# A change to a kernel

A Trainium2 kernel in raw Bass. Each change is traced through the code before it is run; then its result is given, and at the end why.

## The inputs

From the reference program:

~~~python
kernel_name = 'mk_perceiver_d2_seqx_r8_9d4441'
~~~

The reference program's inputs, by name, type and shape:

~~~text
x: float32 [128, 32, 128]
ctx_1024: float32 [128, 257, 128]
L0_xattn_Wk: float32 [128, 128]
L0_xattn_Wv: float32 [128, 128]
L0_xattn_bv: float32 [128]
L0_xattn_Wq: float32 [128, 128]
L0_xattn_bq: float32 [128]
L0_xattn_Wo: float32 [128, 128]
L0_xattn_bo: float32 [128]
L0_attn_Wq: float32 [128, 128]
L0_attn_bq: float32 [128]
L0_attn_Wk: float32 [128, 128]
L0_attn_bk: float32 [128]
L0_attn_Wv: float32 [128, 128]
L0_attn_bv: float32 [128]
L0_attn_Wpos: float32 [128, 128]
L0_attn_Wf: float32 [128, 128]
L0_attn_bf: float32 [128]
L0_attn_u: float32 [16, 8]
L0_attn_v: float32 [16, 8]
L0_attn_gamma: float32 [128]
L0_attn_beta: float32 [128]
L0_ffn_Wg: float32 [128, 8]
L0_ffn_alpha: float32 [8]
L0_ffn_ln_w: float32 [8, 128]
L0_ffn_ln_b: float32 [8, 128]
L0_ffn_fc1_w: float32 [8, 128, 512]
L0_ffn_fc1_b: float32 [8, 512]
L0_ffn_fc2_w: float32 [8, 512, 128]
L0_ffn_fc2_b: float32 [8, 128]
L1_xattn_Wq: float32 [128, 128]
L1_xattn_Wk: float32 [128, 128]
L1_xattn_Wv: float32 [128, 128]
L1_xattn_Wo: float32 [128, 128]
L1_xattn_bo: float32 [128]
L1_attn_w_q: float32 [128, 128]
L1_attn_w_k: float32 [128, 32]
L1_attn_w_v: float32 [128, 32]
L1_attn_w_o: float32 [128, 128]
L1_attn_norm_w: float32 [128]
L1_ffn_router_w: float32 [8, 128]
L1_ffn_w1: float32 [8, 128, 512]
L1_ffn_w2: float32 [8, 512, 128]
~~~

## The kernel

This version passes the check below. Parts that the changes do not touch are left out, as marked.

~~~python
from contextlib import ExitStack
import numpy as np
import concourse.bass as bass
from concourse import mybir
from concourse.alu_op_type import AluOpType as ALU
F32 = mybir.dt.float32
I32 = mybir.dt.int32
U32 = mybir.dt.uint32
ACT = mybir.ActivationFunctionType
AX = mybir.AxisListType
DS = bass.ds
P = 128
# ... lines 13 to 17 left out
HALF = TILES // 2
# ... lines 19 to 22 left out
E, F, FC = 8, 512, 4
# ... lines 24 to 77 left out
class Tile:
    def __init__(self, step, p, stage, halves=HALF, unroll=2):
        self.half, self.par, self.unroll = step + (p - stage) // unroll, (p - stage) % unroll, unroll
        self.two = self.par % 2
        self.known = isinstance(step, int)
        self.live = not self.known or 0 <= self.half < halves
# ... lines 84 to 86 left out
    def cols(self, width=P):
        return DS(self.n * width, width) if not self.known else slice(self.n * width, (self.n + 1) * width)
# ... lines 89 to 92 left out
    def past(self, back=1):
        return not self.known or self.n >= back
    def unit(self, u, back=0, each=16):
        return self.n * each + u + 1 - back
    def past_unit(self, u, back, each=16):
        return not self.known or self.n * each + u >= back
    def before(self, back=1, each=1):
        return (self.n + 1 - back) * each
def over_tiles(eng, stages, work, halves=HALF, unroll=2):
    if unroll > 2:
        halves = halves * 2 // unroll
    lag = -(-stages // unroll)
    first = lag + 1
    for step in range(first):
        for p in range(unroll):
            work(lambda s, a=step, b=p: Tile(a, b, s, halves, unroll))
    with eng.Fori(first, halves) as step:
        for p in range(unroll):
            work(lambda s, a=step, b=p: Tile(a, b, s, halves, unroll))
    for step in range(halves, halves + lag):
        for p in range(unroll):
            work(lambda s, a=step, b=p: Tile(a, b, s, halves, unroll))
class Tail:
# ... lines 116 to 146 left out
    def pool_all(self, pool):
# ... lines 148 to 153 left out
        for out, a, b in self.forms:
            for dst, x, y, op in ((f, mv[:, :, 1], a, ALU.mult), (f, f, b, ALU.add), (out[:, :], f, C_POW, ALU.pow)):
                if step:
                    pool.wait_ge(self.pool_step, step)
                nc.gpsimd.tensor_tensor(dst, x, const(y), op).then_inc(self.pool_step, 1)
                step += 1
        nc.gpsimd.tensor_tensor(m.MEAN[:, :], mv[:, :, 0], const(C_ONES), ALU.mult).then_inc(self.pool_step, 1)
    def pool(self, pool, t):
# ... lines 162 to 167 left out
        for out, a, b in self.forms:
            r = self.rstd[:, 0:1]
            for n, (dst, x, y, op) in enumerate(((r, mv[:, 1:2], a, ALU.mult), (r, r, b, ALU.add),
                                                 (out[:, t.cols(1)], r, C_POW, ALU.pow))):
                nc.gpsimd.tensor_tensor(dst, x, m.const[:, y:y + 1], op).then_inc(self.pool_step, 1)
# ... lines 173 to 183 left out
def setup_pass(m):
# ... lines 185 to 196 left out
    with nc.Block() as block:
        @block.sync
        def _(sp):
# ... lines 200 to 202 left out
            for dst, src in loads:
                sp.dma_start(dst, src).then_inc(loaded, 16)
# ... lines 205 to 208 left out
        def _(pe):
# ... lines 210 to 216 left out
            for n, (vec, wt, row) in enumerate(bias):
                dst = m.ps[2 + n][:, 0:D]
                if vec:
                    k = m.colidx[vec]
                    mm(dst, m.cols[:, k:k + 1].broadcast_to([D, P]), ws[wt][:, :], start=True, stop=False)
                mm(dst, ones_row, m.rows[0:1, row * D:(row + 1) * D], start=not vec, stop=True).then_inc(folded, 1)
# ... lines 223 to 225 left out
        def _(dve):
# ... lines 227 to 235 left out
            for n, dst in enumerate((m.b0, m.bA, m.bX)):
                nc.vector.tensor_copy(dst[:, :], m.ps[2 + n][:, 0:D]).then_inc(evac, 1)
# ... lines 238 to 248 left out
def cross_one_head(m):
# ... lines 250 to 260 left out
    with ExitStack() as own, nc.Block() as block:
# ... lines 262 to 271 left out
        def bank_read(pe, a, b, read_a, read_b):
            if a.known and not a.live:
# ... lines 274 to 279 left out
        def _(sp):
# ... lines 281 to 287 left out
            over_tiles(sp, 2, work)
        @block.tensor
        def _(pe):
# ... lines 291 to 354 left out
            over_tiles(pe, STAGES, work)
        @block.scalar
        def _(act):
# ... lines 358 to 407 left out
            over_tiles(act, STAGES, work)
        @block.vector
        def _(dve):
# ... lines 411 to 421 left out
                    nc.vector.tensor_reduce(nmax[:, t.par:t.par + 1], ps[3 + t.par][:, 0:CTX], AX.X, ALU.max,
                                            negate=True).then_inc(s["maxed"], 1)
                t = at(3)
                if t.live:
                    dve.wait_ge(s["pT_ps"], t.nth())
                    if t.past(2):
                        dve.wait_ge(s["o_ps"], t.before(2))
                    nc.vector.tensor_copy(pT[:85, t.par, 2, :], ps[5][:85, 2 * P:3 * P])
                    nc.vector.tensor_copy(pT[:KC, t.par, 0:2, :], ps[5][:KC, 0:2 * P]).then_inc(s["pT"], 1)
                    if t.past(2):
                        dve.wait_ge(s["o"], t.before(2))
                    nc.vector.reciprocal(recip[:, t.par:t.par + 1], total[:, t.par:t.par + 1]).then_inc(s["recip"], 1)
                t = at(6)
                if t.live:
                    dve.wait_ge(s["y_ps"], t.nth())
                    dve.wait_ge(s["xb"], t.nth())
                    nc.vector.tensor_tensor(m.X[:, t.cols()], ps[7][:, 0:D], xb[:, t.par, :],
                                            ALU.add).then_inc(tail.x_new, 1)
                    tail.dve(dve, t)
                t = at(7)
                if t.live:
                    dve.wait_ge(tail.pool_step, t.nth(tail.steps))
                    if t.past(2):
                        dve.wait_ge(s["z2T_ps"], t.before(2))
                    normed(m, z2[:, t.par, :], t, m.RN).then_inc(s["z2"], 1)
            over_tiles(dve, STAGES, work)
        @block.gpsimd
        def _(pool):
            def work(at):
                t = at(4)
                if t.live:
                    if t.past(2):
                        pool.wait_ge(tail.x_new, t.before(2))
                    nc.gpsimd.tensor_tensor(xb[:, t.par, :], m.X[:, t.cols()], m.b0[:, :], ALU.add).then_inc(s["xb"], 1)
                t = at(6)
                if t.live:
                    tail.pool(pool, t)
                t = at(2)
                if t.live:
                    if t.past(2):
                        pool.wait_ge(s["o_ps"], t.before(2))
                    pool.dma_start(ctxN[:, t.par], m.ctxN_dram[DS(t.n, 1)].rearrange(
                        "a p (b c d) -> p (a b) c d", b=B4, c=3)).then_inc(rows_in[t.par], 16)
            over_tiles(pool, STAGES, work)
def relative_scores(m):
    nc, ps = m.nc, m.ps
    done, moved, stored = m.sem("p3_done"), m.sem("p3_moved"), [m.sem(f"p3_stored{n}") for n in range(4)]
    moved_a = m.sem("p3_moved_a")
    with ExitStack() as own, nc.Block() as block:
        rows = own.enter_context(nc.sbuf_tensor("p3_rows", [P, 4, H * LEN], F32))
        @block.tensor
        def _(pe):
            for i in range(LEN):
                if i >= 8:
                    pe.wait_ge(moved_a if i % 2 else moved, (i - 8) // 2 + 1)
                bank = ps[i % 8][:, :].rearrange("p (h j) -> p h j", j=LEN)
                last = nc.tensor.matmul(bank[:, :, 0:i + 1], m.QV[:, i::LEN], m.ptab[:, :, LEN - i:LEN + 1],
                                        start=True, stop=(i == LEN - 1))
                if i < LEN - 1:
                    last = nc.tensor.matmul(bank[:, :, i + 1:LEN], m.QV[:, i + 1::LEN], m.ptab[:, :, 0:LEN - 1 - i],
                                            start=False, stop=True)
                last.then_inc(done, 1)
        @block.vector
        def _(dve):
            for i in range(0, LEN, 2):
                dve.wait_ge(done, i + 1)
                if i >= 4:
                    dve.wait_ge(stored[i % 4], 16 * (i // 4))
                nc.vector.tensor_copy(rows[:, i % 4, :], ps[i % 8][:, :]).then_inc(moved, 1)
        @block.scalar
        def _(act):
            for i in range(1, LEN, 2):
                act.wait_ge(done, i + 1)
                if i >= 4:
                    act.wait_ge(stored[i % 4], 16 * (i // 4))
                nc.scalar.activation(rows[:, i % 4, :], ps[i % 8][:, :], ACT.Copy).then_inc(moved_a, 1)
        @block.sync
        def _(sp):
            for i in range(LEN):
                sp.wait_ge(moved_a if i % 2 else moved, i // 2 + 1)
# ... lines 502 to 507 stand in the diff
        "z", "zT_ps", "zT", "qk_ps", "v_ps", "q", "k", "v", "k_dve", "k_pool", "scores", "summed", "maxed",
        "shifted", "probs", "pT_ps", "pT", "o_ps", "recip", "o", "oT_ps", "oT", "y_ps", "xb", "zres", "ones",
        "experts_in", "b1_ps", "scaled")}
    bd_in = [m.sem(name + "_bd_in_a"), m.sem(name + "_bd_in_b")]
    tail = Tail(m, name, [sinks(m, "z")] + ([sinks(m, "ln")] if relative else []))
    ident = c[:, C_ID:C_ID + P]
    col = lambda n: m.cols[:, m.colidx[n]:m.colidx[n] + 1]
    scale = float(D if relative else HD) ** -0.5
    STAGES = 5
    BY_DVE = 3 if relative else 2
    BY_POOL = B4 - BY_DVE
    with ExitStack() as own, nc.Block() as block:
        sb = lambda n, shape: own.enter_context(nc.sbuf_tensor(name + "_" + n, shape, F32))
        z, qT, kT = (sb(n, [P, 2, P]) for n in ("z", "qT", "kT"))
        zT4 = sb("zT4", [P, 2, B4, H4, LEN])
        k_all = sb("k_all", [P, 2, B4, H, LEN])
        v_all = sb("v_all", [P, 2, B4 * G, H4, HD + 1])
        bd = sb("bd", [P, 2, H * LEN])
        score, prob = sb("score", [P, 2, H * LEN]), sb("prob", [P, 2, H * LEN])
        mx, recip = sb("mx", [P, 2, H]), sb("recip", [P, 2, H])
        pT = sb("pT", [P, 2, G, P])
        o, oT, xb, zres = (sb(n, [P, 2, P]) for n in ("o", "oT", "xb", "zres"))
        wq = m.w["Wq_a" if relative else "w_q"][:, :]
        if relative:
            wk, wv = m.w["Wk_a"][:, :], m.w["Wv_a"][:, :]
        else:
            wk, wv = m.w["w_k"][:, :], m.w["w_v"][:, :]
        wo = m.w["Wf" if relative else "w_o"][:, :]
        rope = c[:, C_ROPE:C_ROPE + LEN].unsqueeze(1).broadcast_to([P, B4, LEN])
        by_seq = lambda ap: ap.rearrange("p (b i) -> p b i", i=LEN)
        by_head = lambda ap: ap.rearrange("p (h j) -> p h j", j=LEN)
        @block.sync
        def _(sp):
            def work(at):
                t = at(2)
                if t.live:
                    if t.past(2):
# ... lines 545 to 557 stand in the diff
                t = at(3)
                if t.live:
                    pe.wait_ge(s["q"], t.nth())
                    pe.wait_ge(s["k_dve"], t.nth(BY_DVE))
                    pe.wait_ge(s["k_pool"], t.nth(BY_POOL))
                    if t.past(2):
                        pe.wait_ge(s["summed"], t.before(2))
                    for b in range(B4):
                        last = nc.tensor.matmul(ps[3 + t.par][b * LEN:(b + 1) * LEN, :],
                                                qT[:, t.par, b * LEN:(b + 1) * LEN], k_all[:, t.par, b],
                                                start=True, stop=True, tile_position=(0, b * LEN))
                    last.then_inc(s["scores"], 1)
                t = at(1)
                if t.live:
                    pe.wait_ge(s["zT"], t.nth())
                    if t.past():
                        pe.wait_ge(s["q"], t.before())
                        pe.wait_ge(s["k"], t.before())
                    nc.tensor.matmul(ps[1][:, 0:P], wq, zT4[:, t.par, :, 0, :], start=True, stop=True)
                    nc.tensor.matmul(ps[1][:, P:2 * P], wk, zT4[:, t.par, :, 0, :], start=True, stop=True).then_inc(s["qk_ps"], 1)
                t = at(4)
                if t.live:
                    pe.wait_ge(s["probs"], t.nth())
                    if t.past():
                        pe.wait_ge(s["pT"], t.before())
                    for g in range(G):
                        last = nc.tensor.transpose(ps[5][:, g * P:(g + 1) * P], prob[:, t.par, g * P:(g + 1) * P], ident)
                    last.then_inc(s["pT_ps"], 1)
                t = at(2)
                if t.live:
                    if t.past():
                        pe.wait_ge(s["v"], t.before(1, H4))
                    for b in range(B4):
                        last = nc.tensor.matmul(ps[2][:, b * D:(b + 1) * D], zT4[:, t.par, b], wv, start=True, stop=True)
                    last.then_inc(s["v_ps"], 1)
                t = at(5)
                if t.live:
                    pe.wait_ge(s["o"], t.nth())
                    if t.past():
                        pe.wait_ge(tail.x_new, t.before())
                    nc.tensor.transpose(ps[7][:, P:2 * P], o[:, t.par, :], ident).then_inc(s["oT_ps"], 1)
                t = at(4)
                if t.live:
                    pe.wait_ge(s["pT"], t.nth())
                    pe.wait_ge(s["v"], t.nth(H4))
                    if t.past():
                        pe.wait_ge(s["o"], t.before())
                    for b in range(B4):
                        for g in range(G):
                            w = H4 * (HD + 1)
                            last = nc.tensor.matmul(ps[6][b * LEN:(b + 1) * LEN, g * w:(g + 1) * w],
                                                    pT[:, t.par, g, b * LEN:(b + 1) * LEN],
                                                    v_all[:, t.par, b * G + g], start=True, stop=True,
                                                    tile_position=(0, b * LEN))
                    last.then_inc(s["o_ps"], 1)
                t = at(5)
                if t.live:
                    pe.wait_ge(s["oT"], t.nth())
                    nc.tensor.matmul(ps[7][:, 0:D], oT[:, t.par, :], wo, start=True, stop=True).then_inc(s["y_ps"], 1)
                t = at(0)
                if t.live:
                    pe.wait_ge(s["z"], t.nth())
                    if t.past():
                        pe.wait_ge(s["zT"], t.before())
                    nc.tensor.transpose(ps[0][:, 0:P], z[:, t.par, :], ident).then_inc(s["zT_ps"], 1)
                t = at(0)
                if relative and t.known and t.n in range(TILES, TILES + E // 2):
                    pe.wait_ge(s["experts_in"], 16 * 6)
                    pe.wait_ge(s["zT"], TILES)
                    for e in range(2 * (t.n - TILES), 2 * (t.n - TILES) + 2):
                        for k in range(e * FC, (e + 1) * FC):
                            last = nc.tensor.matmul(ps[0][:, k:k + 1], m.w1[:, k * P:(k + 1) * P], m.ln_b[:, e:e + 1],
                                                    start=True, stop=True)
                        last.then_inc(s["b1_ps"], 1)
            over_tiles(pe, STAGES, work)
        @block.scalar
        def _(act):
            def work(at):
                t = at(1)
                if t.live and relative:
                    act.wait_ge(s["qk_ps"], t.nth())
                    if t.past(2):
                        act.wait_ge(s["scores"], t.before(2))
                    nc.scalar.activation(qT[:, t.par, :], ps[1][:, 0:P], ACT.Identity,
                                         bias=m.bqu[:, 0:1]).then_inc(s["q"], 1)
                    if t.past(2):
                        act.wait_ge(s["k_dve"], t.before(2, BY_DVE))
                        act.wait_ge(s["k_pool"], t.before(2, BY_POOL))
                    nc.scalar.activation(kT[:, t.par, :], ps[1][:, P:2 * P], ACT.Identity,
                                         bias=col("bk_a")).then_inc(s["k"], 1)
                t = at(4)
                if t.live:
                    act.wait_ge(s["pT_ps"], t.nth())
                    if t.past(2):
                        act.wait_ge(s["o_ps"], t.before(2))
                    nc.scalar.activation(pT[:, t.par], ps[5][:, :].rearrange("p (g n) -> p g n", g=G),
                                         ACT.Copy).then_inc(s["pT"], 1)
                t = at(5)
                if t.live:
                    act.wait_ge(s["oT_ps"], t.nth())
                    if t.past(2):
                        act.wait_ge(s["y_ps"], t.before(2))
                    nc.scalar.activation(oT[:, t.par, :], ps[7][:, P:2 * P], ACT.Copy).then_inc(s["oT"], 1)
                t = at(2)
                if t.live:
                    act.wait_ge(s["v_ps"], t.nth())
                    act.wait_ge(s["ones"], 3)
                    if t.past(2):
                        act.wait_ge(s["o_ps"], t.before(2))
                    for h in range(H4):
                        rows = slice(h * LEN, (h + 1) * LEN)
                        nc.scalar.activation(v_all[rows, t.par, :, h, 0:HD],
                                             ps[2][rows, :].rearrange("p (n h d) -> p n h d", h=H4, d=HD)[:, :, h, :],
                                             ACT.Copy).then_inc(s["v"], 1)
                t = at(0)
                if t.live:
                    act.wait_ge(s["zT_ps"], t.nth())
                    if t.past(2):
                        act.wait_ge(s["v_ps"], t.before(2))
                    four = by_seq(ps[0][:, 0:P]).unsqueeze(2).broadcast_to([P, B4, H4, LEN])
                    if relative:
                        nc.scalar.activation(zT4[:, t.par], four, ACT.Identity, scale=col("gamma"),
                                             bias=col("beta")).then_inc(s["zT"], 1)
                    else:
                        nc.scalar.activation(zT4[:, t.par], four, ACT.Copy,
                                             scale=col("norm_w")).then_inc(s["zT"], 1)
                t = at(3)
                if t.live:
                    act.wait_ge(s["shifted"], t.nth())
                    if t.past(2):
                        act.wait_ge(s["pT_ps"], t.before(2))
                    nc.scalar.activation(prob[:, t.par, :], score[:, t.par, :], ACT.Exp, scale=scale).then_inc(s["probs"], 1)
                t = at(1)
                if relative and t.known and t.n in range(TILES, TILES + E // 2):
                    for e in range(2 * (t.n - TILES), 2 * (t.n - TILES) + 2):
                        act.wait_ge(s["b1_ps"], e + 1)
                        w = m.w1[:, e * F:(e + 1) * F]
                        nc.scalar.activation(w, w, ACT.Copy, scale=m.ln_w[:, e:e + 1]).then_inc(s["scaled"], 1)
            over_tiles(act, STAGES, work)
        @block.vector
        def _(dve):
            def spread(t, b):
                return nc.vector.tensor_tensor(
                    k_all[:, t.par, b], kT[:, t.par, b * LEN:(b + 1) * LEN].unsqueeze(1).broadcast_to([P, H, LEN]),
                    c[:, C_M16:C_M16 + H].unsqueeze(2).broadcast_to([P, H, LEN]), ALU.mult)
            nc.vector.memset(v_all[:, :, :, :, :], 0.0).then_inc(s["ones"], 1)
            dve.wait_ge(s["ones"], 1)
            for par in range(2):
                nc.vector.tensor_copy(v_all[:, par, :, :, HD], c[:, C_M4P:C_M4P + H4].unsqueeze(1).broadcast_to(
                    [P, B4 * G, H4])).then_inc(s["ones"], 1)
            def work(at):
# ... lines 709 to 770 left out
            over_tiles(dve, STAGES, work)
            if relative:
                dve.wait_ge(s["b1_ps"], E)
                nc.vector.tensor_tensor(m.bias[:, :].rearrange("p (e f) -> p e f", e=E)[:, :, D:D + FC],
                                        ps[0][:, 0:E * FC].rearrange("p (e f) -> p e f", f=FC),
                                        m.b1[:, :].rearrange("p (e f) -> p e f", f=FC), ALU.add).then_inc(s["scaled"], 1)
        @block.gpsimd
        def _(pool):
# ... lines 779 to 782 left out
                    if t.past(2):
                        pool.wait_ge(s["scores"], t.before(2))
                    for b in range(BY_DVE, B4):
                        nc.gpsimd.tensor_tensor(
                            k_all[:, t.par, b],
                            kT[:, t.par, b * LEN:(b + 1) * LEN].unsqueeze(1).broadcast_to([P, H, LEN]),
                            c[:, C_M16:C_M16 + H].unsqueeze(2).broadcast_to([P, H, LEN]), ALU.mult).then_inc(s["k_pool"], 1)
                t = at(3)
                if t.live:
                    pool.wait_ge(s["maxed"], t.nth())
                    sc = by_head(score[:, t.par, :])
                    nc.gpsimd.tensor_tensor(sc, sc, mx[:, t.par, :].unsqueeze(2).broadcast_to([P, H, LEN]),
                                            ALU.subtract).then_inc(s["shifted"], 1)
                t = at(6)
                if t.live:
                    tail.pool(pool, t)
                t = at(4)
                if t.live:
                    if t.past(2):
                        pool.wait_ge(tail.x_new, t.before(2))
                    if relative:
                        more = m.bA[:, :]
                    else:
                        pool.wait_ge(s["zres"], t.nth())
                        more = zres[:, t.par, :]
                    nc.gpsimd.tensor_tensor(xb[:, t.par, :], m.X[:, t.cols()], more, ALU.add).then_inc(s["xb"], 1)
            over_tiles(pool, STAGES + 1, work)
def relative_attention(m):
    self_attention(m, "p4", True)
def causal_attention(m):
    self_attention(m, "p8", False)
def cross_many_heads(m):
    nc, ps, c = m.nc, m.ps, m.const
    LAST = 2 * P
    s = {n: m.sem("p6_" + n) for n in (
        "z", "zT_ps", "zT", "q_ps", "q", "k_ps", "k", "v_ps", "v", "scores", "last", "maxed", "shifted", "mT_ps", "mT",
        "p_last", "sT", "probs", "sums_ps", "masked", "halves", "recip", "oT", "y_ps", "xb", "zeroed")}
    ctx_in = [m.sem("p6_ctx_in_a"), m.sem("p6_ctx_in_b")]
    vl_in = [m.sem("p6_vl_in_a"), m.sem("p6_vl_in_b")]
    experts_in = m.sem("p6_experts_in")
    y_in, added = [m.sem("p6_y_in_a"), m.sem("p6_y_in_b")], m.sem("p6_added")
    tail = Tail(m, "p6", [sinks(m, "z"), sinks(m, "rms")])
    ident = c[:, C_ID:C_ID + P]
    ones, second = c[:, C_ONES:C_ONES + P], c[:, C_SECOND:C_SECOND + P]
    s0 = float(D) ** -0.5
    quad = m.quad[:, :].rearrange("p (g n) -> p g n", g=G)
    with ExitStack() as own, nc.Block() as block:
        sb = lambda n, shape: own.enter_context(nc.sbuf_tensor("p6_" + n, shape, F32))
        ctxT = sb("ctxT", [P, 2, B4, CTX])
        z, zT, oT, xb = (sb(n, [P, 2, P]) for n in ("z", "zT", "oT", "xb"))
        q_all = sb("q_all", [P, 2, B4, H4, LEN])
        kT, v, vl = sb("kT", [P, B4, CTX]), sb("v", [P, B4, 2, P]), sb("vl", [P, 2, B4, LEN])
        nm, nmT, p_last = sb("nm", [P, 2, P]), sb("nmT", [P, 2, P]), sb("p_last", [P, B4, P])
        pT = sb("pT", [P, 2, G, 2 * P])
        masked = sb("masked", [P, 2, H4, LEN])
        halves, recip = sb("halves", [P, 2, LEN]), sb("recip", [P, LEN])
        y = sb("y", [P, 2, TOPK * D])
        joined = Tail(m, "p6_joined", [sinks(m, "z")], (sb("bnst", [P, 2, 6]), sb("mv", [P, 2, 2]), sb("rstd", [P, 4])))
        gates = m.gates[:, :, :].rearrange("p t k -> p (t k)")
        results = m.ys_dram[0:TOPK * TOKENS, :].rearrange("(n k) d -> n (k d)", k=TOPK)
        last_values = m.vl_dram.rearrange("(t b) (g e) -> g t b e", b=B4, g=G)
        def seq(t, b, back=0):
            return t.unit(b, back, B4)
        def past(t, b, back):
            return t.past_unit(b, back, B4)
        @block.sync
        def _(sp):
            def work(at):
                t = at(0)
                if t.live:
                    if t.past(2):
                        sp.wait_ge(joined.x_new, t.before(2))
                    sp.dma_start(y[:, t.par, :], results[t.cols(), :]).then_inc(y_in[t.par], 16)
                t = at(2)
                if t.live:
                    if t.past(2):
                        sp.wait_ge(s["v_ps"], t.before(2, B4))
                    sp.dma_start(ctxT[:, t.par], m.ctxT_dram[:, t.cols(B4 * CTX)].rearrange(
                        "d (b k) -> d b k", k=CTX)).then_inc(ctx_in[t.par], 16)
                    if t.past(2):
# ... lines 863 to 872 stand in the diff
            def scores(t, b):
                pe.wait_ge(s["q"], t.nth())
                pe.wait_ge(s["k"], seq(t, b))
                if past(t, b, 2):
                    pe.wait_ge(s["probs"], seq(t, b, 2))
                for g in range(G):
                    rows = slice(32 * g, 32 * g + 32)
                    last = mm(quad[:, g, 0:CTX], q_all[rows, t.par, b], kT[rows, b, :],
                              start=True, stop=True, tile_position=(32 * g, 0))
                last.then_inc(s["scores"], 1)
            def scores_turned(t, b, following):
                pe.wait_ge(s["mT"], seq(t, b))
                if following.live:
                    pe.wait_ge(s["maxed"], seq(t, b, -1))
                else:
                    pe.wait_ge(s["probs"], seq(t, b, 1))
                for n in range(2):
                    for g in range(G):
                        rows = slice(32 * g, 32 * g + 32)
                        mm(quad[:, g, n * P:(n + 1) * P], kT[rows, b, n * P:(n + 1) * P], q_all[rows, t.par, b],
                           start=True, stop=False, tile_position=(32 * g, 0))
                    for g in range(G):
                        two = slice(32 * g, 32 * g + 2)
                        last = mm(quad[:, g, n * P:(n + 1) * P], second[two, :], nmT[two, b % 2, :],
                                  start=False, stop=True, tile_position=(32 * g, 0))
                last.then_inc(s["sT"], 1)
            def keys(t, b):
                pe.wait_ge(ctx_in[t.par], t.nth_of_pair(16))
                if past(t, b, 1):
                    pe.wait_ge(s["k"], seq(t, b, 1))
                mm(ps[4][:, 0:CTX], m.w["WkT_x"][:, :], ctxT[:, t.par, b, :], start=True, stop=True).then_inc(s["k_ps"], 1)
            def values(t, b):
                if past(t, b, 1):
                    pe.wait_ge(s["v"], seq(t, b, 1))
                for n in range(2):
                    last = mm(ps[5][:, n * P:(n + 1) * P], ctxT[:, t.par, b, n * P:(n + 1) * P],
                              m.w["WvT_x"][:, :], start=True, stop=True)
                last.then_inc(s["v_ps"], 1)
            def weigh(t, b):
                pe.wait_ge(s["probs"], seq(t, b))
                pe.wait_ge(s["v"], seq(t, b))
                pe.wait_ge(s["p_last"], seq(t, b))
                pe.wait_ge(vl_in[t.par], t.nth_of_pair(16))
                if past(t, b, 1):
                    pe.wait_ge(s["masked"], seq(t, b, 1))
                for n in range(2):
                    for g in range(G):
                        rows = slice(32 * g, 32 * g + 32)
                        mm(ps[6][rows, 0:P], v[:, b, n, rows], pT[:, b % 2, g, n * P:(n + 1) * P],
                           start=(n == 0), stop=False, tile_position=(0, 32 * g), skip_group_check=True)
                for g in range(G):
                    rows, one = slice(32 * g, 32 * g + 32), slice(32 * g, 32 * g + 1)
                    mm(ps[6][rows, 0:P], vl[one, t.par, b, :], p_last[one, b, :],
                       start=False, stop=True, tile_position=(32 * g, 32 * g), skip_group_check=True)
                for n in range(2):
                    for g in range(G):
                        rows = slice(32 * g, 32 * g + 32)
                        mm(ps[6][rows, P:2 * P], ones[:, 0:32], pT[:, b % 2, g, n * P:(n + 1) * P],
                           start=(n == 0), stop=False, tile_position=(0, 32 * g), skip_group_check=True)
                for g in range(G):
                    rows, one = slice(32 * g, 32 * g + 32), slice(32 * g, 32 * g + 1)
                    last = mm(ps[6][rows, P:2 * P], ones[one, 0:32], p_last[one, b, :],
                              start=False, stop=True, tile_position=(32 * g, 32 * g), skip_group_check=True)
                last.then_inc(s["sums_ps"], 1)
            def turn_max(t, u, b, cur, nxt, prev):
                pe.wait_ge(s["shifted"], seq(t, u))
                if b == 1 and nxt.live:
                    pe.wait_ge(s["zT"], nxt.nth())
                elif b == 2 and nxt.live:
                    pe.wait_ge(s["q"], nxt.nth())
                elif b == 3 and prev.live:
                    pe.wait_ge(tail.x_new, prev.nth())
                elif past(t, u, 1):
                    pe.wait_ge(s["mT"], seq(t, u, 1))
                nc.tensor.transpose(ps[7][:, 0:P], nm[:, u % 2, :], ident).then_inc(s["mT_ps"], 1)
            def steps(at):
                cur, nxt, prev = at(3), at(2), at(4)
                for b in range(B4):
                    if cur.live:
                        scores_turned(cur, b, cur if b + 1 < B4 else nxt)
# ... lines 953 to 981 left out
            over_tiles(pe, 4, steps)
        @block.scalar
        def _(act):
# ... lines 985 to 1015 left out
            over_tiles(act, 4, steps)
        def gate(t, k):
            n = t.n * TOPK + k
            return gates[:, n:n + 1] if t.known else gates[:, DS(n, 1)]
        @block.vector
        def _(dve):
# ... lines 1022 to 1052 left out
            def steps(at):
                cur, nxt, prev = at(3), at(2), at(4)
                for b in range(B4):
# ... lines 1056 to 1060 left out
                    done, u0 = (cur, b - 1) if b else (prev, B4 - 1)
                    if done.live:
                        mask(done, u0)
# ... lines 1064 to 1073 left out
                    if done.live:
                        finish(done, u0)
# ... lines 1076 to 1106 left out
            over_tiles(dve, 4, steps)
        @block.gpsimd
        def _(pool):
# ... lines 1110 to 1120 left out
            over_tiles(pool, 4, steps)
def lay_out_experts(f):
    def first(w):
        return w.transpose(1, 0, 2).reshape(D, E * F)
    def second(w):
        return w.reshape(E, FC, P, D).transpose(2, 0, 1, 3).reshape(P, E * FC * D)
    return {
        "Wg": f["L0_ffn_Wg"], "router_T": f["L1_ffn_router_w"].T,
        "w1_0": first(f["L0_ffn_fc1_w"]), "w2_0": second(f["L0_ffn_fc2_w"]),
        "w1_1": first(f["L1_ffn_w1"]), "w2_1": second(f["L1_ffn_w2"]),
        "ln_wT": f["L0_ffn_ln_w"].T, "ln_bT": f["L0_ffn_ln_b"].T,
        "b1_T": f["L0_ffn_fc1_b"].reshape(E, FC, P).transpose(2, 0, 1).reshape(P, E * FC),
        "b2": np.tile(f["L0_ffn_fc2_b"].reshape(1, E * D), (P, 1)), "alpha": np.tile(f["L0_ffn_alpha"][None], (P, 1)),
    }
def route(m, name, layer):
# ... lines 1136 to 1145 left out
    scaled = layer == 0
    LOADS = 2 if scaled else 1
    with ExitStack() as own, nc.Block() as block:
# ... lines 1149 to 1162 left out
        full, before = sb("full", [P, E, TILES]), sb("before", [P, E, E])
# ... lines 1164 to 1181 left out
        def _(pe):
# ... lines 1183 to 1207 left out
            over_tiles(pe, STAGES, work, unroll=SETS)
# ... lines 1209 to 1213 left out
        def _(act):
# ... lines 1215 to 1235 left out
            over_tiles(act, STAGES, work, unroll=SETS)
# ... lines 1237 to 1239 left out
        def _(dve):
# ... lines 1241 to 1305 left out
            over_tiles(dve, STAGES, work, unroll=SETS)
# ... lines 1307 to 1319 left out
            stages = [
# ... lines 1321 to 1337 left out
                lambda: ts(m.job_expert[:, AROUND:AROUND + JOBS], job[:, :], float(F), None, ALU.mult),
# ... lines 1339 to 1358 left out
        def _(pool):
# ... lines 1360 to 1373 left out
            over_tiles(pool, STAGES, work, unroll=SETS)
            for sem in scattered:
                pool.wait_ge(sem, TILES // SETS * 16 * TOPK)
def experts(m, name, layer):
# ... lines 1378 to 1384 left out
    gelu = ACT.Gelu_apprx_tanh if layer == 0 else ACT.Gelu
    ident = m.const[:, C_ID:C_ID + P]
    biased = layer == 0
    with ExitStack() as own, nc.Block() as block:
# ... lines 1389 to 1392 left out
        w, h, aT = (sb(n, [P, 2, F]) for n in ("w", "h", "aT"))
        def experts_of(engine, half, first):
# ... lines 1395 to 1397 left out
            return nc.values_load_multi_w_load_instructions(
                ap, engines=[engine], min_val=0, max_val=(E - 1) * F, skip_runtime_bounds_check_because=
                "route() sums one expert's first column, or none, into each entry")[1]
        @block.sync
        def _(sp):
# ... lines 1403 to 1410 left out
            over_tiles(sp, STAGES, work, HALVES, SETS)
        @block.gpsimd
        def _(pool):
# ... lines 1414 to 1424 left out
            over_tiles(pool, STAGES, work, HALVES, SETS)
# ... lines 1426 to 1428 left out
        def _(pe):
            held = []
            def work(at):
# ... lines 1432 to 1435 left out
                if t.live:
# ... lines 1437 to 1439 left out
                    for f in range(FC):
                        last = nc.tensor.matmul(ps[6 + t.two][:, 0:D], aT[:, t.two, f * P:(f + 1) * P],
                                                m.w2[:, DS(held[p] + f * D, D)], start=(f == 0), stop=(f == FC - 1))
# ... lines 1443 to 1459 left out
            over_tiles(pe, STAGES, work, HALVES, SETS)
        @block.scalar
        def _(act):
# ... lines 1463 to 1480 left out
            over_tiles(act, STAGES, work, HALVES, SETS)
        @block.vector
        def _(dve):
            held = []
            def work(at):
# ... lines 1486 to 1500 left out
                if t.live:
                    if t.past(2):
                        dve.wait_ge(s["h_ps"], t.before(2))
                    nc.vector.tensor_scalar(w[:, t.two, :], m.w1[:, DS(held[p + SECOND - FIRST], F)], 1.0, None,
# ... lines 1505 to 1514 left out
            over_tiles(dve, STAGES, work, HALVES, SETS)
def combine(m, name):
# ... lines 1517 to 1521 left out
    with ExitStack() as own, nc.Block() as block:
# ... lines 1523 to 1527 left out
        def _(sp):
            for n in range(TILES // GROUP):
                tiles = slice(n * GROUP, (n + 1) * GROUP)
# ... lines 1531 to 1561 left out
def build(nc, a, out, upto=99):
    m = Chip()
    m.nc = nc
    with ExitStack() as ctx:
# ... lines 1566 to 1589 left out
        m.b1, m.ln_w, m.ln_b = sb("b1", [P, E * FC]), sb("ln_w", [P, E]), sb("ln_b", [P, E])
        m.job_row, m.job_expert = sb("job_row", [P, JOBS], I32), sb("job_expert", [P, AROUND + JOBS + AROUND], I32)
        m.w1, m.w2 = sb("w1", [P, E * F]), sb("w2", [P, E * F])
        m.bias = sb("bias", [P, E * F])
# ... lines 1594 to 1653 left out
~~~

## The check

Each version is built for the chip and then run in the instruction-level simulator with its race detector on. The run must end, and the outputs must be finite and agree with the reference within bounds. A version can fail by a data race, a semaphore race, a deadlock, NaN or inf, wrong values, a read of memory that it has not written, or a refusal by the build. The simulator fills memory that was never written with NaN and refuses most reads of bytes that still belong to an earlier tile.

## Change 1, to the kernel above

~~~diff
--- before.py
+++ after.py
@@ -502,6 +502,10 @@
                 sp.dma_start(m.bd_dram[:, i, :], rows[:, i % 4, :]).then_inc(stored[i % 4], 16)
             for n in range(4):
                 sp.wait_ge(stored[n], 16 * (LEN // 4))
+def load_expert(m, eng, layer, e, done):
+    part = slice(e * F, (e + 1) * F)
+    eng.dma_start(m.w1[:, part], m.a[f"w1_{layer}"][:, part]).then_inc(done, 16)
+    eng.dma_start(m.w2[:, part], m.a[f"w2_{layer}"][:, part]).then_inc(done, 16)
 def self_attention(m, name, relative):
     nc, ps, c = m.nc, m.ps, m.const
     s = {n: m.sem(name + "_" + n) for n in (
@@ -545,13 +549,15 @@
                         sp.wait_ge(s["summed"], t.before(2))
                     sp.dma_start(bd[:, t.par, :], m.bd_dram.rearrange("s i n -> (s i) n")[t.cols(), :]
                                  ).then_inc(bd_in[t.par], 16)
+                    if t.known and 1 <= t.n <= E:
+                        load_expert(m, sp, 0, t.n - 1, s["experts_in"])
             if relative:
-                for dst, src in ((m.w1, "w1_0"), (m.w2, "w2_0"), (m.ln_w, "ln_wT"), (m.ln_b, "ln_bT"), (m.b1, "b1_T")):
+                over_tiles(sp, E + 2, work)
+                for dst, src in ((m.ln_w, "ln_wT"), (m.ln_b, "ln_bT"), (m.b1, "b1_T")):
                     sp.dma_start(dst[:, :], m.a[src]).then_inc(s["experts_in"], 16)
                 sp.dma_start(m.bias[:, :].rearrange("p (e f) -> p e f", e=E)[:, :, 0:D],
                              m.a["b2"].rearrange("p (e d) -> p e d", e=E)).then_inc(s["experts_in"], 16)
-                over_tiles(sp, 2, work)
-                sp.wait_ge(s["experts_in"], 16 * 6)
+                sp.wait_ge(s["experts_in"], 16 * (2 * E + 4))
         @block.tensor
         def _(pe):
             def work(at):
@@ -863,10 +869,10 @@
                         sp.wait_ge(s["sums_ps"], t.before(2, B4))
                     sp.dma_start(vl[0:P:LEN, t.par], last_values[:, DS(t.n, 1)].rearrange(
                         "g a b e -> g (a b) e")).then_inc(vl_in[t.par], 16)
-            sp.dma_start(m.w1[:, :], m.a["w1_1"]).then_inc(experts_in, 16)
-            sp.dma_start(m.w2[:, :], m.a["w2_1"]).then_inc(experts_in, 16)
-            over_tiles(sp, 2, work)
-            sp.wait_ge(experts_in, 32)
+                    if t.known and 1 <= t.n <= E:
+                        load_expert(m, sp, 1, t.n - 1, experts_in)
+            over_tiles(sp, E + 2, work)
+            sp.wait_ge(experts_in, 16 * 2 * E)
         @block.tensor
         def _(pe):
             mm = nc.tensor.matmul
~~~

### Trace

1. Hunks in the diff's order.
 - New `load_expert`: for expert e it copies columns e*F to (e+1)*F of `m.w1` and `m.w2`, each DMA adding 16 to `done`.
 - `self_attention`, `sp` work: at stage 2, for known tiles 1 to E, two DMAs are issued on `s["experts_in"]`.
 - `self_attention`, `if relative`: the whole `m.w1` and `m.w2` loads go; `over_tiles(sp, E + 2, work)` now precedes the `ln_w`, `ln_b`, `b1` and `b2` loads; the final `sp` wait becomes `16 * (2 * E + 4)`.
 - `cross_many_heads`, `sp`: the two whole loads are replaced by per-expert loads on `experts_in`; the loop takes `E + 2` stages; the final wait is `16 * 2 * E`.

2. Are the slices legal? E = 8 and F = 512, so `m.w1` and `m.w2` are `[P, 4096]`. For e = 7 the part is 3584:4096, inside both. `first` lays `w1` out as `reshape(D, E * F)`, and `second` lays `w2` out as `E * FC * D` = 8*4*128 = 4096 columns, 512 per expert. One slice is therefore exactly one expert in both. DRAM to SBUF on the `sp` queue needs no cast. No tile is added, so there is no space question.

3. Does the longer loop still visit every tile once? With stages = 10 and unroll = 2, `lag` = 5 and `first` = 6. At stage 2 a tile has `half = step + (p - 2) // 2`, which is step - 1.
 - Static steps 0 to 5 give halves -1 to 4. Half -1 is not live; the rest are tiles 0 to 9, all known.
 - The `Fori` covers steps 6 to HALF-1, which are halves 5 to HALF-2.
 - The trailing steps give half HALF-1, then halves that are not live.
 Every tile is visited once if HALF is at least 7. The line that sets TILES is left out, so that condition is not settled here. Experts 0 to 7 are loaded at tiles 1 to 8, inside the static prologue. Trailing tiles cannot satisfy `t.n <= E` under that condition.

4. Does the causal call load experts by accident? `work` holds `load_expert` without testing `relative`, but the printed call `over_tiles(sp, E + 2, work)` stands under `if relative:`. With `relative` false that `work` is never run. This closes.

5. How many increments does `s["experts_in"]` now take in p4? Experts give 8 * 2 = 16 DMAs; `ln_w`, `ln_b`, `b1` and `b2` give 4. The total is 20 * 16 = 320. The last `sp` wait is `16 * (2 * E + 4)` = 320, which agrees.

6. Is there another waiter on that semaphore? In `pe`, at stage 0 for `t.n in range(TILES, TILES + E // 2)`, the line is `pe.wait_ge(s["experts_in"], 16 * 6)`. The diff does not touch it. Before, six DMAs made 96, so 96 meant everything had landed. Now 96 is 96 of 320. By program order the first six DMAs are `w1` and `w2` of experts 0, 1 and 2.

7. Which increments can meet 96? The pair for tile 1 is issued, then those for tiles 2, 3, 4 and on, with only `s["summed"]` waits between them. `t.before(2)` concerns the attention score two tiles back and does not show the latest expert pairs to have landed. So the pair of tile 4 can be in flight while that of tile 3 is incomplete, and likewise up to tile 8. The Trainium skill's page on DMA states that a DMA's completion is sixteen separate +1 writes, that completion is not FIFO per issuing engine, and that DMAs in flight sharing one semaphore can fill each other's count. The value 96 can thus be passed by a mixture of increments from later DMAs while these loads are in flight. This is a partial count, in the printed code.

8. What is read behind that wait? For t.n = TILES, e = 0 and 1, the matmul reads `m.w1[:, k * P:(k + 1) * P]` and `m.ln_b[:, e:e + 1]`. For t.n = TILES + 3, it reads experts 6 and 7. The `ln_b` DMA is the 18th of the 20, issued only after the whole `sp` loop. `pe.wait_ge(s["zT"], TILES)` orders PE against ACT and bank 0, not against the `ln_b` load.

9. Can `ln_b` really be late? For the last tile n = TILES-1, `sp` waits `summed` at `t.before(2)` = TILES-2, which needs tile TILES-3 summed. PE issues the scores of tile TILES-3 at step HALF, p = 0, in stage 3 (half = HALF - 2, parity 1). The same PE pass, at its end, reaches the t.n = TILES expert matmuls. So the `ln_b` DMA is issued close to those reads, and nothing holds the reads back. An unordered read, possibly of bytes never written, stands behind the bad wait.

10. Do other engines share the gap? ACT scales `m.w1` in place by `m.ln_w` after only `s["b1_ps"]`; DVE reads `m.b1` after `s["b1_ps"]` at E. Both were covered through PE's wait on 96 and are no longer covered. They come after PE's wait.

11. In `cross_many_heads`, 16 DMAs give 256, and `sp.wait_ge(experts_in, 16 * 2 * E)` is 256, the full total. At stage 0 the longer loop gives half = step, so the `y` loads cover halves 0 to HALF-1 once, under the condition of step 3. No printed PE line waits on this semaphore; lines 953 to 981 are left out. No fault appears here.

12. Ranking. No cycle arises: 96 is always reachable, and the final totals agree. The first fault is PE's wait at 96 on a semaphore that takes 320 from overlapping DMAs. It holds on every schedule and is met before the expert matmuls. The unordered reads of `ln_b`, `ln_w` and `b1` follow from it, as a data race or a read of unwritten bytes. The forecast is a semaphore race, with a data race the nearest alternative.

Verdict before the run: it fails with a semaphore race (chance of passing: 3 in 100).

### Result

The version read memory that it had not written, or went out of bounds.

~~~text
RuntimeError: Attempt to read data for sbuf tensor sb_ln_b (id: 28) accessed memory that's uninitialized
~~~

## Trying a fix

Steps 6 and 9 found this. The message's `sb_ln_b` is `m.ln_b`, read by PE behind `16 * 6` = 96 of 320 increments. PE has to wait for all 20 DMAs, `16 * (2 * E + 4)`, which also covers ACT's `m.ln_w` and DVE's `m.b1` through `s["b1_ps"]`.

~~~diff
--- before.py
+++ after.py
@@ -629,5 +629,5 @@
                 t = at(0)
                 if relative and t.known and t.n in range(TILES, TILES + E // 2):
-                    pe.wait_ge(s["experts_in"], 16 * 6)
+                    pe.wait_ge(s["experts_in"], 16 * (2 * E + 4))
                     pe.wait_ge(s["zT"], TILES)
                     for e in range(2 * (t.n - TILES), 2 * (t.n - TILES) + 2):
~~~

At 320 every expert DMA has landed, so no mixture of increments can pass the wait. The new risk is a cycle: `sp` needs `summed` of tile TILES-3 before its last loads. PE issues those scores earlier in the pass that first waits, and all its other work of that pass precedes the wait, so `summed` should arrive. The left-out DVE lines and the `cross_many_heads` loads, not yet reached, carry the remaining doubt. Chance of passing: 88 in 100.

The patched version passed the check.

The run confirms that the count of 320 is reachable and closes the reported read in the simulator; the patched version was not run on a chip. The patch cures the fault and keeps the change's per-expert loads. PE's first expert matmuls wait also for the `w2` and `b2` loads, which they do not read, as they did before the change.

## Why change 1 failed

The deciding rule is the Trainium skill's, from its page on DMA: only the full completion count shows that data has landed. In the kernel before the change, six DMAs made exactly 96, the full total, so the same line protected every load. With that order missing, a chip can multiply by stale SBUF bytes, so it would be harmed (not run).

The trace in hindsight. Step 12 went wrong, in its ranking. It put the semaphore race first and made the unwritten read a mere consequence.

A mixture of increments, as in step 7, is in general a weakness of a partial count, but no run reported it at this wait. It is not needed for this failure: 16 expert DMAs give 256, above 96, even if every one has landed in order. A wait that can be met before `ln_b` is issued does not protect it, whichever increments meet it.

Step 8's order, set against step 9's `t.before(2)` reckoning, already pointed to bytes not yet written. Step 9 softened this to "possibly". The message confirms the read, though not which matmul made it.

The exposed `ln_w` and `b1` accesses of step 10 are covered in the patched version: PE's wait at 320 precedes its `b1_ps` increments, on which ACT and DVE wait.

To carry over. When a change splits or reorders DMAs on one shared semaphore, recompute every remaining wait: its count must not be reachable before the loads that are read behind it have landed. The new full total always meets that. If earlier loads alone meet an old threshold, check whether a later load's first reader can run before that load lands, and rank that unwritten read on its own.
